# A change to a kernel

A Trainium2 kernel in raw Bass. Each change is traced through the code before it is run; then its result is given, and at the end why.

## The inputs

From the reference program:

~~~python
kernel_name = 'mk_xattn_ffn_d2_seqx_r4_88db03'
~~~

The reference program's inputs, by name, type and shape:

~~~text
x: float32 [8, 512, 256]
ctx_1024: float32 [8, 512, 256]
mask_BxS2_bf1: bool [8, 512]
L0_xattn_Wq: float32 [256, 256]
L0_xattn_bq: float32 [256]
L0_xattn_Wk: float32 [256, 256]
L0_xattn_bk: float32 [256]
L0_xattn_Wv: float32 [256, 256]
L0_xattn_bv: float32 [256]
L0_xattn_Wo: float32 [256, 256]
L0_xattn_bo: float32 [256]
L0_ffn_gate_w: float32 [16, 256]
L0_ffn_e_bias: float32 [16]
L0_ffn_gate_proj: float32 [16, 128, 256]
L0_ffn_up_proj: float32 [16, 128, 256]
L0_ffn_down_proj: float32 [16, 256, 128]
L0_ffn_shared_gate_w: float32 [128, 256]
L0_ffn_shared_up_w: float32 [128, 256]
L0_ffn_shared_down_w: float32 [256, 128]
L1_xattn_gm: float32 [256]
L1_xattn_bm: float32 [256]
L1_xattn_gl: float32 [256]
L1_xattn_bl: float32 [256]
L1_xattn_Wq: float32 [256, 1024]
L1_xattn_Wk: float32 [256, 1024]
L1_xattn_Wv: float32 [256, 1024]
L1_xattn_Wo: float32 [1024, 256]
L1_ffn_gate_w: float32 [8, 256]
L1_ffn_w_gate: float32 [8, 256, 352]
L1_ffn_w_up: float32 [8, 256, 352]
L1_ffn_w_down: float32 [8, 352, 256]
L1_ffn_sw_gate: float32 [256, 704]
L1_ffn_sw_up: float32 [256, 704]
L1_ffn_sw_down: float32 [704, 256]
~~~

## The kernel

This version passes the check below. Parts that the changes do not touch are left out, as marked.

~~~python
from contextlib import ExitStack
import concourse.bass as bass
from concourse import mybir
P = 128
B, S, D = 8, 512, 256
TPB = S // P
NT = B * TPB
DC = D // P
EPS = 1e-5
H0 = 16
HD0 = D // H0
STRIDE = 16
# ... lines 13 to 18 left out
H1, HD1 = 16, 64
INNER = H1 * HD1
KEYS = 2 * S
NKT = KEYS // P
SCALE1 = HD1 ** -0.5
NPAIR = H1 // 2
NQUAD = H1 // 4
# ... lines 26 to 37 left out
HI, LO = 0, 1
PASSES = [(LO, HI), (HI, LO), (HI, HI)]
# ... lines 40 to 42 left out
    def done(self, instruction, by=1):
# ... lines 44 to 49 left out
    def sb(name, shape, dt=F32):
        return ctx.enter_context(nc.sbuf_tensor(name, shape, dt))
# ... lines 52 to 65 left out
def ln_vector(dve, s, n, src, st, mv, ve, rs, dst):
# ... lines 67 to 78 left out
    for t in range(TPB):
        dve.tensor_scalar(dst(t), src(t), mv[:, t, 0:1], rs[:, t:t + 1], ALU.subtract,
                          ALU.mult).then_inc(s["xhat"], 1)
# ... lines 82 to 92 left out
def layer0_attention(nc, io, res, ident):
    with ExitStack() as ctx:
        sb, ps, sem = scope(nc, ctx)
        xT = sb("a_xT", [P, DC, B * S])
        cT = sb("a_cT", [P, DC, B * S])
        with ExitStack() as inner:
# ... lines 99 to 111 left out
            x_turned, c_turned, x_out, c_out = (sem1(f"a_{n}") for n in ("x_turned", "c_turned", "x_out", "c_out"))
            with nc.Block() as block:
# ... lines 114 to 139 left out
                def _(dve):
# ... lines 141 to 146 left out
                    def emit(b, i, k):
# ... lines 148 to 150 left out
                        dve.tensor_copy(xT[:, :, bass.ds(b * S, S)], px[k][:, :, :]).then_inc(x_out, 1)
# ... lines 152 to 154 left out
                def _(act):
                    for k in range(2):
                        act.copy(ahead[:, 2 + k:3 + k], ident[:, 0:1]).then_inc(c_out, 1)
                    def emit(b, i, k):
# ... lines 159 to 161 left out
                        act.copy(cT[:, :, bass.ds(b * S, S)], pc[k][:, :, :]).then_inc(c_out, 1)
# ... lines 163 to 183 left out
        with ExitStack() as inner:
            sb2, ps2, sem2 = scope(nc, inner)
            w = {n: sb2(f"a_w{n}", [P, DC, D]) for n in "qkvo"}
            bias = {n: sb2(f"a_b{n}", [P, DC]) for n in "qkv"}
            bqs = sb2("a_bqs", [P, DC])
            bo = sb2("a_bo", [P, D])
            own = sb2("a_own", [P, S // 2])
# ... lines 191 to 195 left out
            pr = sb2("a_pr", [P, 2, S])
# ... lines 197 to 199 left out
            PT = sb2("a_PT", [P, 4, S])
            OT = sb2("a_OT", [P, DC, S])
# ... lines 202 to 204 left out
            mrow = sb2("a_mrow", [B, KEYS], F32R)
# ... lines 206 to 208 left out
            pT = ps2("a_pT", [P, 2, S])
            (w_in, own_ready, bqs_ready, k_done, k_ready, v_done, v_ready, vk_turned, vk_ready, q_done, q_ready,
             s_done, max_ready, shifted, exp_ready, sum_ready, rcp_ready, probs_ready, p_turned, p_ready, pv_done,
             o_ready, y_done, y_added, biased) = (sem2("a_" + n) for n in (
# ... lines 213 to 220 stand in the diff
                @block.sync
                def _(sp):
                    for n in "qkvo":
                        sp.dma_start(w[n][:, :, :], io[f"w{n}0"]).then_inc(w_in, 16)
                    for n in "qkv":
                        sp.dma_start(bias[n][:, :], io[f"b{n}0"]).then_inc(w_in, 16)
# ... lines 227 to 232 stand in the diff
                    pool.wait_ge(own_ready, 1)
                    v = own[:, :].rearrange("p (h j) -> p h j", j=KPH)
                    pool.affine_select(out=v, in_=v, compare_op=ALU.is_ge, fill=0.0, base=0,
                                       pattern=[[-HD0, H0 // 2], [0, KPH]], channel_multiplier=1).then_inc(own_ready, 1)
# ... lines 237 to 240 left out
                    for b in range(B):
                        r = res[:, b * TPB:(b + 1) * TPB, :]
                        pool.tensor_tensor(r, r, bo[:, :].rearrange("p (o d) -> p o d", o=1).to_broadcast([P, TPB, D]),
                                           ALU.add).then_inc(biased, 1)
                    pool.dma_start(m8[:, :], io["mask"]).then_inc(m_in, 16)
                    pool.wait_ge(m_in, 16)
                    pool.memset(mrow[:, S:KEYS].bitcast(F32), 0.0).then_inc(m_ready, 1)
                    pool.tensor_scalar(mrow[:, 0:S].rearrange("b (h j) -> b j h", j=KPH),
                                       m8[:, :].rearrange("b (j h) -> b j h", h=STRIDE), -1.0, MASKED, ALU.add, ALU.mult
                                       ).then_inc(m_ready, 1)
                    pool.wait_ge(m_ready, 2)
                    pool.dma_start(io["mask_bias"], mrow[:, :].bitcast(F32)).then_inc(m_out, 16)
                    pool.wait_ge(wr_in, 48)
                    for q in range(NQUAD):
                        hi = wq[:, HI, :, :, :].rearrange("p w c n -> p (w c) n")
                        src = wr[:, :, :, q * 256:(q + 1) * 256].rearrange("p w c n -> p (w c) n")
                        if q:
                            pool.wait_ge(wq_out, 16 * q)
                        pool.tensor_copy(hi, src).then_inc(wq_hi, 1)
                        pool.wait_ge(wq_hi, q + 1)
                        pool.tensor_tensor(wq[:, LO, :, :, :].rearrange("p w c n -> p (w c) n"), src, hi.bitcast(F32),
                                           ALU.subtract).then_inc(wq_lo, 1)
                        pool.wait_ge(wq_lo, q + 1)
                        pool.dma_start(io["w_split"][q].rearrange("p a w c n -> p (a w c n)"),
                                       wq[:, :, :, :, :].rearrange("p a w c n -> p (a w c n)").bitcast(F32)
                                       ).then_inc(wq_out, 16)
                    pool.wait_ge(m_out, 16)
                    pool.wait_ge(wq_out, 16 * NQUAD)
                @block.tensor
                def _(pe):
# ... lines 271 to 297 left out
                    def scores(b, k, qt):
# ... lines 299 to 306 left out
                        last.then_inc(s_done, 1)
# ... lines 308 to 363 left out
                def _(dve):
# ... lines 365 to 370 left out
                    def keys_values(b, m, done, ready, n, out):
# ... lines 372 to 374 left out
                        for c in range(DC):
                            dve.scalar_tensor_tensor(out[:, c, :], pKV[:, m, c * 256:(c + 1) * 256],
                                                     bias[n][:, c:c + 1], own[:, :], ALU.add,
                                                     ALU.mult).then_inc(ready, 1)
                    def shift(b, qt):
                        n, k = TPB * b + qt + 1, qt % 2
                        dve.wait_ge(s_done, n)
                        dve.tensor_reduce(mx[:, k, :], heads(pS[:, k, :]), AX.X, ALU.max).then_inc(max_ready, 1)
                        dve.wait_ge(max_ready, n)
                        dve.tensor_tensor(heads(sc[:, k, :]), heads(pS[:, k, :]), each(mx[:, k, :]),
                                          ALU.subtract).then_inc(shifted, 1)
# ... lines 386 to 469 left out
def moe_routes(nc, io, res, ident, XH, Wt, tag, E, route, rows=None):
    with ExitStack() as ctx:
        sb, ps, sem = scope(nc, ctx)
# ... lines 473 to 475 left out
        st = sb(f"{tag}_st", [P, TPB, 6])
# ... lines 477 to 562 left out
def chosen(dve, c, v, E, top, beats, rank, sel):
    v3, r3 = (x.rearrange("p (g e) -> p g e", e=E) for x in (v, rank))
# ... lines 565 to 590 left out
    n = c.done(dve.tensor_tensor(Wt[:, :, 0:E], sel.rearrange("p (t e) -> p t e", e=E), over(tot, E, "last"),
                                 ALU.mult))
# ... lines 593 to 624 left out
        n = c.done(dve.tensor_tensor(g, g, over(gsel[:, :], PG0, "last"), ALU.mult))
# ... lines 626 to 640 left out
def moe_experts(nc, io, res, ident, XH, Wt, tag, NX, F, source=None, skip=0, column=0, beside=Nothing()):
# ... lines 642 to 649 left out
    with ExitStack() as ctx:
        sb, ps, sem = scope(nc, ctx)
# ... lines 652 to 685 left out
        with nc.Block() as block:
# ... lines 687 to 752 left out
            def _(act):
                def split(e, j):
                    act.wait_ge(d_done, e * UPE - UPE + AHEAD if not isinstance(e, int) or e > 1 else AHEAD)
                    act.wait_ge(raw_gu_in, 16 * (e + 1))
                    for m, (out, raw) in enumerate(pieces(j)):
                        if m == 1:
                            act.wait_ge(raw_d_in, 16 * nsplit * (e + 1))
                        act.copy(out[:, HI, :], raw).then_inc(w_hi, 1)
# ... lines 761 to 775 left out
            def _(pool):
                for k in range(AHEAD):
                    pool.memset(ahead[:, k:k + 1], 0.0).then_inc(lo_done, 1)
                def split(e, j):
                    for m, (out, raw) in enumerate(pieces(j)):
                        pool.wait_ge(w_hi, NW * e + m + 1)
                        pool.tensor_tensor(out[:, LO, :], raw, out[:, HI, :].bitcast(F32), ALU.subtract
                                           ).then_inc(w_lo, 1)
# ... lines 784 to 797 left out
            def _(dve):
# ... lines 799 to 802 left out
                def mult(e, j, u):
# ... lines 804 to 829 left out
        sb, ps, sem = scope(nc, ctx)
# ... lines 831 to 834 left out
def route1(nc, io, sb, sem, pl, Wt, logits_done, tag, picked, slots_dram):
# ... lines 836 to 840 left out
    shifted, exp_done, steps = (sem(f"{tag}_{n}") for n in ("shifted", "exp_done", "steps"))
# ... lines 842 to 858 left out
        dve.tensor_tensor(by_token, pl[:, :, :], over(tot[:, :], E1, "last"), ALU.subtract).then_inc(shifted, 1)
# ... lines 860 to 864 left out
        n = c.done(dve.tensor_tensor(by_token, by_token, over(tot[:, :], E1, "last"), ALU.mult))
# ... lines 866 to 878 left out
def layer1_plan(nc, picked, Wt, slot, wk, bexp):
    TE = NT * E1
    with ExitStack() as ctx:
        sb, ps, sem = scope(nc, ctx)
# ... lines 883 to 897 left out
        with nc.Block() as block:
# ... lines 899 to 912 left out
            def _(dve):
# ... lines 914 to 925 left out
                step(dve.tensor_tensor(more, over(total, NT, "last"), over(thr[:, :], E1, "ahead"), ALU.is_gt))
# ... lines 927 to 939 left out
                n_ = prefix(dve, c, cnt, cnt2, E1, lambda a, i, j: v3(a)[:, :, i:j])
# ... lines 941 to 950 left out
        self.rows, self.slot, self.xslots, self.sent = rows, slot, xslots, 0
# ... lines 952 to 965 left out
        self.res, self.slot, self.wk, self.yslots = res, slot, wk, yslots
# ... lines 967 to 1006 left out
def layer1_blocks(nc, io, ident, bexp, xslots, yslots):
    with ExitStack() as ctx:
        sb, ps, sem = scope(nc, ctx)
# ... lines 1010 to 1039 left out
        with nc.Block() as block:
# ... lines 1041 to 1106 left out
            def _(act):
# ... lines 1108 to 1116 left out
                def emit(j, i, k):
# ... lines 1118 to 1124 left out
                    if within(j, 2, NBLK + 1):
# ... lines 1126 to 1128 left out
                        act.copy(y[:, k, :], pY[:, :]).then_inc(y_ready, 1)
                for_blocks(act, emit)
            @block.vector
            def _(dve):
                def emit(j, i, k):
                    if within(j, 0, NBLK - 1):
# ... lines 1135 to 1137 left out
                        dve.tensor_tensor(h[:, k, :], sg[:, k, :], pU[k][:, :], ALU.mult).then_inc(h_ready, 1)
# ... lines 1139 to 1146 left out
def layer1_ffn(nc, io, res, ident):
    xslots = nc.dram_tensor("x_slots", (NBLK * P, D), F32, kind="Internal").ap()
    yslots = nc.dram_tensor("y_slots", (NBLK * P, D), F32, kind="Internal").ap()
    with ExitStack() as ctx:
        sb, ps, sem = scope(nc, ctx)
        Wt = sb("m1_Wt", [P, NT, E1 + NS1])
        XH = sb("m1_XH", [P, 2, DC, B * S], F32R)
        slot = sb("m1_slot", [P, TOPK1, NT], mybir.dt.uint32)
        wk = sb("m1_wk", [P, TOPK1, NT])
        bexp = sb("m1_bexp", [P, NBLK], mybir.dt.int32)
        with ExitStack() as inner:
# ... lines 1158 to 1163 left out
            moe_experts(nc, io, res, ident, XH, Wt, "ea", 1, F1, "e1", 0, E1, Dispatch(sem1, rows, slot, xslots))
        layer1_blocks(nc, io, ident, bexp, xslots, yslots)
        moe_experts(nc, io, res, ident, XH, Wt, "eb", 1, F1, "e1", 1, E1 + 1,
                    Combine(sb, sem, res, slot, wk, yslots, io["out"]))
def layer1_keys_in(nc, io, res, ident, kv):
    with ExitStack() as ctx:
        sb, ps, sem = scope(nc, ctx)
        cin = sb("c_cin", [P, 2, TPB, D])
        xh = sb("c_xh", [P, 2, 2, TPB, D])
        st = sb("c_st", [P, 2, TPB, 6])
# ... lines 1174 to 1184 left out
        with nc.Block() as block:
# ... lines 1186 to 1207 left out
            def _(pool):
                def emit(b, i, k):
                    for m in range(2):
                        pool.wait_ge(y_hi, 2 * b + m + 1)
                        pool.tensor_tensor(ys[:, k, m, LO, :, :], yf[:, k, m, :, :],
                                           ys[:, k, m, HI, :, :].bitcast(F32), ALU.subtract).then_inc(y_lo, 1)
                for_batches(pool, emit)
            @block.scalar
            def _(act):
# ... lines 1217 to 1219 left out
                def emit(b, i, k):
# ... lines 1221 to 1227 left out
                    for m in range(2):
                        act.wait_ge(turned, 2 * b + m + 1)
                        for c in range(DC):
                            act.activation(yf[:, k, m, c, :], px[k][m][:, c, :], ACT.Identity,
                                           bias=gb[:, m, 1, c:c + 1], scale=gb[:, m, 0, c:c + 1]).then_inc(y_done, 1)
                        act.wait_ge(y_done, DC * (2 * b + m + 1))
                        act.copy(ys[:, k, m, HI, :, :], yf[:, k, m, :, :]).then_inc(y_hi, 1)
                for_batches(act, emit)
            @block.vector
            def _(dve):
                def normalise(b, i, k):
# ... lines 1239 to 1259 left out
                    for m in range(2):
                        for t in range(TPB):
                            dve.tensor_scalar(xh[:, k, m, t, :], src[m](t), mv[:, m, t, 0:1], rs[:, m, t:t + 1],
                                              ALU.subtract, ALU.mult).then_inc(xhat, 1)
# ... lines 1264 to 1270 left out
            def _(pe):
                def emit(b, i, k):
# ... lines 1273 to 1275 left out
                    for m in range(2):
                        for t in range(TPB):
                            for c in range(DC):
                                last = pe.transpose(px[k][m][:, c, t * P:(t + 1) * P],
                                                    xh[:, k, m, t, c * P:(c + 1) * P], ident[:, :])
# ... lines 1281 to 1290 stand in the diff
class Step:
    def __init__(self, g, parity, by2, b=None, batch_half=None, off=None):
        self.g, self.parity, self.by2, self.b, self.batch_half, self.off = g, parity, by2, b, batch_half, off
NSTEP = B * NPAIR
def split(u):
    kind = u.rstrip("0123456789")
    return kind, int(u[len(kind):] or 0)
def present(kind, st):
    if not isinstance(st.g, int):
# ... lines 1300 to 1306 stand in the diff
    return st.g < NSTEP
PROLOGUE = "Q KK VV0 VV1 S0 S1 S2 S3 S4 S5 S6 S7 N".split()
def order(st):
    units = PROLOGUE if isinstance(st.g, int) and st.g == -1 else WHOLE[st.parity]
    return [split(u) for u in units if present(split(u)[0], st)]
def slot_of(st, unit):
    units = [split(u) for u in (PROLOGUE if isinstance(st.g, int) and st.g == -1 else WHOLE[st.parity])]
    return [u for u in units if u[0] in SLOTTED].index(unit) % SLOTS
def step_before(st):
    if isinstance(st.g, int) and st.g <= 1:
        return {-1: None, 0: Step(-1, 1, None), 1: Step(0, 0, 0, 0, 0, 0)}[st.g]
    return Step(st.g - 1, 1 - st.parity, st.by2 if st.parity else st.by2 - 1)
# ... lines 1319 to 1322 left out
    earlier = [(st, u) for u in reversed(here[:here.index(unit)])]
# ... lines 1324 to 1334 left out
def use(st, kind):
    if isinstance(st.g, int) and st.g == -1:
        before = 0
    elif isinstance(st.g, int) and st.g == 0:
        before = 1
    elif isinstance(st.g, int) and st.g == NSTEP:
        before = 3 * NSTEP - 1
    else:
        before = 3 * st.g
    return before + bank_uses(st).index(kind) + 1
def for_steps(eng, emit, unroll_halves=False):
    emit(Step(-1, 1, None))
    emit(Step(0, 0, 0, 0, 0, 0))
    def four(b, h):
        for off in range(1, 5):
            emit(Step(8 * b + 4 * h + off, off % 2, 4 * b + 2 * h + off // 2, b, h, off))
# ... lines 1351 to 1354 left out
        else:
            with eng.Fori(0, 2) as h:
                four(b, h)
    four(B - 1, 0)
# ... lines 1359 to 1370 stand in the diff
        biased = sb("d_biased", [P, 2, S])
        turn = sb("d_turn", [P, 2])
        V = [sb(f"d_V{k}", [P, NKT, 256]) for k in range(2)]
        pr = sb("d_pr", [P, NKT, 2, S])
# ... lines 1375 to 1402 stand in the diff
            return slots[slot_of(st, (kind, n))]
        def values_before(st):
            return 0 if isinstance(st.g, int) and st.g == -1 else 2 * st.by2 + 2
        def pair(st):
            if isinstance(st.g, int) and st.g == -1:
                return 0, 0, 0
            return (st.parity + 1) % 2, st.g + 1, st.by2 + (1 if st.parity else 0)
        with nc.Block() as block:
            @block.sync
# ... lines 1412 to 1425 stand in the diff
                    if "KK" in (kind for kind, _ in order(st)):
                        if first or st.off == 0:
                            bb = 0
                        elif st.batch_half == 1 and st.off >= 3:
# ... lines 1430 to 1440 stand in the diff
                                     ).partition_broadcast(P)).then_inc(mask_in[j], 16)
                    for what, _ in order(st):
                        if what == "KK" and not first and not st.parity:
                            sp.wait_ge(kk_done, gp + 1)
                            sp.wait_ge(bank_done, use(st, "Q"))
                            if st.off:
                                k = 1 if st.off == 2 else 0
                                nq = (2 * st.batch_half + (3 if st.off == 2 else 4)) % NQUAD
                                if not (isinstance(st.g, int) and st.g >= NSTEP - 4):
                                    sp.dma_start(W[k][:, :, :, :, :].bitcast(F32), wsp[nq]).then_inc(w_in[k], 16)
                                if st.batch_half == 1 and st.off == 2 and not isinstance(st.b, int):
                                    sp.dma_start(kv[:, :, :, :].bitcast(F32), kv_d[bass.ds(st.b + 1, 1)].rearrange(
                                        "b p a c n -> (b p) a c n")).then_inc(kv_in, 16)
                            else:
                                sp.dma_start(W[0][:, :, :, :, :].bitcast(F32), wsp[2]).then_inc(w_in[0], 16)
                for_steps(sp, emit, unroll_halves=True)
            @block.tensor
            def _(pe):
                pe.wait_ge(set_up, SET_UP)
                def emit(st):
                    first = isinstance(st.g, int) and st.g == -1
                    j, gp, by2 = pair(st)
                    T = None if first else NKT * st.g
                    q = st.parity
                    def bank(kind):
                        n = use(st, kind)
                        if not (isinstance(n, int) and n == 1):
                            pe.wait_ge(bank_read, n - 1)
                    def slot_free(kind, n=0):
                        for s, (k_, m) in slot_before(st, (kind, n)):
                            if k_ == "ST":
                                pe.wait_ge(exp_done, NKT * s.g + m + 1)
                            elif k_ == "S":
                                pe.wait_ge(max_done, MAXES * pair(s)[1] + maxes_before(m + 1))
                            elif k_ == "KK":
                                pe.wait_ge(k_lo, pair(s)[1] + 1)
                            elif k_ == "VV":
                                pe.wait_ge(v_read, values_before(s) + m + 1)
# ... lines 1479 to 1492 left out
                    def outputs(par, s, tt, vb):
                        pe.wait_ge(exp_done, tt + 1)
# ... lines 1495 to 1502 left out
                    for what, n in order(st):
                        if not first and st.off in (1, 3) and what == first_use and n == 0:
                            pe.wait_ge(w_in[wk], 16 * (2 * st.b + st.batch_half) + (16 if st.off == 1 else 32))
                            if st.off == 3:
                                pe.wait_ge(kv_in, 16 * (st.b + st.batch_half + 1))
                        if what == "KK":
# ... lines 1509 to 1511 left out
                            last.then_inc(kk_done, 1)
                        elif what == "Q":
                            bank(what)
                            if first:
                                pe.wait_ge(kv_in, 16)
                                pe.wait_ge(w_in[0], 16)
                            project(pm[:, :], 2, 1).then_inc(bank_done, 1)
                        elif what == "VV":
                            out = slot_free(what, n)
                            for t in range(4):
                                kt = 4 * n + t
                                for c in range(DC):
                                    for m, (xp, wp) in enumerate(PASSES):
                                        last = pe.matmul(out[:, t // 2, (t % 2) * 256:(t % 2 + 1) * 256],
                                                         kv[:, xp, c, kt * P:(kt + 1) * P], W[wk][:, wp, 1, c, :],
                                                         start=(c == 0 and m == 0),
                                                         stop=(c == DC - 1 and m == len(PASSES) - 1))
                            last.then_inc(v_done, 1)
                        elif what == "S":
                            m, qt = n // TPB, n % TPB
                            if n == 0:
                                pe.wait_ge(q_hi, gp + 1)
                                pe.wait_ge(k_hi, gp + 1)
                            out = slot_free(what, n)
                            for h in range(2):
                                last = pe.matmul(out[:, h, :], QH[j][own[h], qt * P:(qt + 1) * P],
# ... lines 1538 to 1546 stand in the diff
                                last = pe.matmul(pm[:, qt * P:(qt + 1) * P], nm[:, q, qt, :], identr[:, :], start=True,
                                                 stop=True)
                            last.then_inc(bank_done, 1)
# ... lines 1550 to 1563 stand in the diff
                            if n == 0:
                                pe.wait_ge(o_copied, st.g + 1)
                            outputs(q, n, T + n, vb_now)
                        elif what == "den":
                            bank(what)
                            pe.wait_ge(acc_done, 7 * st.g + 7)
                            for h in range(2):
                                last = pe.matmul(pm[own[h], :], ones[:, :], acc[:, 1 - q, h, :],
# ... lines 1572 to 1595 stand in the diff
                            act.copy(KH[j][:, :].rearrange("p (a n) -> p a n", a=2), slot(st, what)[:, :, :]
                                     ).then_inc(k_hi, 1)
                        elif what == "Q":
                            act.wait_ge(bank_done, use(st, what))
                            if not (isinstance(st.g, int) and st.g <= 0):
                                act.wait_ge(st_done, NKT * st.g)
                            act.mul(QH[j][:, :], pm[:, :], SCALE1).then_inc(q_hi, 1)
                        elif what == "VV":
                            vb = 0 if first else {1: 1, 3: 0}[st.off]
                            act.wait_ge(v_done, values_before(st) + n + 1)
                            if not first:
                                act.wait_ge(pv_done, NKT * st.g + PT)
                            act.copy(V[vb][:, 4 * n:4 * n + 4, :].rearrange("p (a t) n -> p a (t n)", a=2),
                                     slot(st, what, n)[:, :, :]).then_inc(v_read, 1)
                        elif what == "M":
                            act.wait_ge(bank_done, use(st, what))
                            act.copy(QM[:, :], pm[:, :]).then_inc(bank_read, 1)
                        elif what == "den":
                            act.wait_ge(bank_done, use(st, what))
                            act.wait_ge(ot_done, st.g + 1)
# ... lines 1616 to 1626 stand in the diff
                            act.copy(osb[:, q, :], pO[:, :]).then_inc(o_copied, 1)
                for_steps(act, emit)
            @block.vector
            def _(dve):
# ... lines 1631 to 1641 stand in the diff
                                              ALU.subtract).then_inc(k_lo, 1)
                        elif what == "Q":
                            dve.wait_ge(q_hi, gp + 1)
                            dve.scalar_tensor_tensor(QL[j][:, :], pm[:, :], SCALE1, QH[j][:, :].bitcast(F32), ALU.mult,
                                                     ALU.subtract).then_inc(bank_read, 1)
                        elif what == "S":
                            m, qt = n // TPB, n % TPB
# ... lines 1649 to 1655 stand in the diff
                                        dve.wait_ge(max_done, MAXES * gp + 2 * n + h - 1)
                                    elif not (isinstance(gp, int) and gp == 0):
                                        dve.wait_ge(max_done, MAXES * gp)
                                    dve.memset(turn[:, h:h + 1], 0.0)
                                    dve.tensor_tensor_reduce(biased[:, h, :], out[:, h, :], masked[j][:, :], -1.0,
                                                             MASKED, ALU.add, ALU.min,
                                                             nm2[:, j, h * TPB + qt, m:m + 1]).then_inc(max_done, 1)
                            else:
# ... lines 1664 to 1669 stand in the diff
                            dve.tensor_tensor(columns, halves[:, :, :, 0], halves[:, :, :, 1], ALU.min
                                              ).then_inc(max_done, 1)
                        elif what == "r":
                            if n == 0:
                                dve.wait_ge(bank_read, use(st, "den"))
                            quarter = slice(n * P, (n + 1) * P)
                            dve.reciprocal(rb[:, quarter], rb[:, quarter]).then_inc(r_done, 1)
# ... lines 1677 to 1683 stand in the diff
                            r = res[:, bass.ds(TPB * st.b, TPB), :].rearrange("p (a t) d -> p a (t d)", a=2)
                            dve.tensor_tensor(r, r, slot(st, what)[:, :, :], ALU.add).then_inc(y_added, 1)
# ... lines 1686 to 1699 stand in the diff
                    if isinstance(st.g, int) and st.g in (-1, NSTEP):
                        return
                    q = st.parity
                    for s in range(1, NKT):
                        T = NKT * st.g + s
                        pool.wait_ge(exp_done, T + 1)
                        if s == 1:
                            if not (isinstance(st.g, int) and st.g < 2):
                                pool.wait_ge(bank_done, use(step_before(st), "den"))
                            a = pr[:, 0, :, :]
                        else:
                            pool.wait_ge(acc_done, 7 * st.g + s - 1 + 7)
                            a = acc[:, q, :, :]
                        pool.tensor_tensor(acc[:, q, :, :], a, pr[:, s % PT, :, :], ALU.add).then_inc(acc_done, 1)
                for_steps(pool, emit)
# ... lines 1715 to 1727 stand in the diff
            def _(pool):
                pool.memset(ident[:, :], 0.0).then_inc(id_ready, 1)
                pool.wait_ge(id_ready, 1)
                pool.affine_select(out=ident[:, :], in_=ident[:, :], compare_op=ALU.not_equal, fill=1.0, base=0,
                                   pattern=[[-1, P]], channel_multiplier=1).then_inc(id_ready, 1)
        io["out"] = out
        io["w_split"] = nc.dram_tensor("w_split", (NQUAD, P, 2, 3, DC, 256), F32, kind="Internal").ap()
        io["mask_bias"] = nc.dram_tensor("mask_bias", (B, KEYS), F32, kind="Internal").ap()
        for phase in PHASES:
            phase(nc, io, res, ident)
# ... lines 1738 to 1745 left out
def _widths(w):
    return w.reshape(D, NS1, F1).transpose(1, 2, 0)
# ... lines 1748 to 1772 left out
def kernel(**inputs):
# ... lines 1774 to 1778 left out
    arrays, io = {}, {}
    for name, a in laid_out(_np, {k: _np.asarray(v) for k, v in inputs.items()}).items():
        arrays[f"in_{name}_dram"] = a
        io[name] = nc.dram_tensor(f"in_{name}_dram", a.shape, _mybir.dt.from_np(a.dtype), kind="ExternalInput").ap()
# ... lines 1783 to 1786 left out
~~~

## The check

Each version is built for the chip and then run in the instruction-level simulator with its race detector on. The run must end, and the outputs must be finite and agree with the reference within bounds. A version can fail by a data race, a semaphore race, a deadlock, NaN or inf, wrong values, a read of memory that it has not written, or a refusal by the build. The simulator fills memory that was never written with NaN and refuses most reads of bytes that still belong to an earlier tile.

## Change 1, to the kernel above

~~~diff
--- before.py
+++ after.py
@@ -213,8 +213,8 @@
                  "w_in own_ready bqs_ready k_done k_ready v_done v_ready vk_turned vk_ready q_done q_ready s_done "
                  "max_ready shifted exp_ready sum_ready rcp_ready probs_ready p_turned p_ready pv_done o_ready "
                  "y_done y_added biased").split())
-            wr_in, m_in, m_ready, wq_hi, wq_lo, wq_out, m_out = (sem2("a_" + n) for n in (
-                "wr_in m_in m_ready wq_hi wq_lo wq_out m_out").split())
+            wr_in, m_in, m_ready, wq_hi, wq_lo, wq_out, m_out, col_in = (sem2("a_" + n) for n in (
+                "wr_in m_in m_ready wq_hi wq_lo wq_out m_out col_in").split())
             def known(b, *values):
                 return isinstance(b, int) and b in values
             with nc.Block() as block:
@@ -227,6 +227,10 @@
                     sp.dma_start(bo[:, :], io["bo0"].partition_broadcast(P)).then_inc(w_in, 16)
                     for m, n in enumerate("kvq"):
                         sp.dma_start(wr[:, m, :, :], io[f"w{n}1"]).then_inc(wr_in, 16)
+                    sp.wait_ge(m_out, 16)
+                    sp.dma_start(io["mask_col"][:, :], io["mask_bias"].rearrange("b (s p) -> p (b s)", p=P),
+                                 allow_slow_non_contiguous=True).then_inc(col_in, 16)
+                    sp.wait_ge(col_in, 16)
                 @block.gpsimd
                 def _(pool):
                     pool.memset(own[:, :], 1.0).then_inc(own_ready, 1)
@@ -1281,10 +1285,10 @@
                         last.then_inc(turned, 1)
                 for_batches(pe, emit)
 WHOLE = (
-    """M KK Q ST0 ST1 ST2 S0 S1 PV0 PV1 S2 ST3 S3 den PV2 PV3 S4 ST4 r0 ST5 r1 r2 ST6 ST7 S5 PV4 r3 PV5 PV6 PV7 O
-       S6 S7 YY N""".split(),
-    """Q KK M VV0 den S0 ST0 ST1 S1 ST2 ST3 ST4 ST5 ST6 r0 ST7 r1 r2 S2 r3 PV0 PV1 PV2 PV3 S3 S4 S5 PV4 PV5 PV6 PV7
-       S6 S7 VV1 N O YY""".split())
+    """M KK Q ST0 ST1 ST2 S0 S1 PV0 PV1 S2 ST3 S3 den PV2 PV3 r0 S4 ST4 r1 ST5 r2 r3 ST6 ST7 oh S5 ol PV4 PV5
+       PV6 PV7 O S6 S7 YY N""".split(),
+    """Q KK M VV0 den S0 ST0 ST1 S1 ST2 ST3 ST4 ST5 ST6 r0 ST7 r1 r2 S2 r3 PV0 PV1 PV2 PV3 oh S3 ol S4 S5 PV4 PV5
+       PV6 PV7 S6 S7 VV1 N O YY""".split())
 BANK = ("M", "Q", "den")
 SLOTS = 3
 SLOTTED = ("ST", "S", "KK", "VV", "YY")
@@ -1300,7 +1304,7 @@
         return True
     if st.g == -1:
         return kind in ("Q", "KK", "VV", "S", "N")
-    if kind in ("den", "r", "YY"):
+    if kind in ("den", "r", "oh", "ol", "YY"):
         return st.g > 0
     if kind in ("Q", "KK", "VV", "S", "N"):
         return st.g < NSTEP - 1
@@ -1359,12 +1363,13 @@
     for off in range(1, 4):
         emit(Step(NSTEP - 4 + off, off % 2, NSTEP // 2 - 2 + off // 2, B - 1, 1, off))
     emit(Step(NSTEP, 0, NSTEP // 2, B - 1, 1, 4))
-def layer1_pairs(nc, io, res, ident, kv_d, wsp, mb):
+def layer1_pairs(nc, io, res, ident, kv_d, wsp, mb, mask_col):
     with ExitStack() as ctx:
         sb, ps, sem = scope(nc, ctx)
         kv = sb("d_kv", [P, 2, DC, KEYS], F32R)
         W = [sb(f"d_W{k}", [P, 2, 3, DC, 256], F32R) for k in range(2)]
-        KH, KL, KM = ([sb(f"d_{n}{j}", [P, KEYS], F32R) for j in range(2)] for n in ("KH", "KL", "KM"))
+        KH, KL = ([sb(f"d_{n}{j}", [P, KEYS], F32R) for j in range(2)] for n in ("KH", "KL"))
+        first_row = sb("d_first_row", [P, P], F32R)
         QH, QL = ([sb(f"d_{n}{j}", [P, S], F32R) for j in range(2)] for n in ("QH", "QL"))
         QM = sb("d_QM", [P, S], F32R)
         masked = [sb(f"d_masked{j}", [P, S]) for j in range(2)]
@@ -1375,28 +1380,29 @@
         acc = sb("d_acc", [P, 2, 2, S])
         osb = sb("d_osb", [P, 2, S])
         rb = sb("d_rb", [P, S])
-        OT = sb("d_OT", [P, 2, S])
-        Wo = sb("d_Wo", [P, NPAIR, D])
+        OT = sb("d_OT", [P, S])
+        OS = sb("d_OS", [P, 2, S], F32R)
+        Wo = sb("d_Wo", [P, NPAIR, 2, D], F32R)
         nm2 = sb("d_nm2", [P, 2, 8, 2])
         nm = sb("d_nm", [P, 2, TPB, P], F32R)
         identr = sb("d_identr", [P, P], F32R)
         ones = sb("d_ones", [P, HD1])
-        onerow = sb("d_onerow", [1, KEYS], F32R)
+        key_bias = sb("d_key_bias", [P, 2, NKT])
         ahead = sb("d_ahead", [P, 8])
         slots = [ps(f"d_p{k}", [P, 2, S]) for k in range(SLOTS)]
         pO = ps("d_pO", [P, S])
         pm = ps("d_pm", [P, S])
-        (set_up, set_rows, wo_in, kv_in, bank_done, bank_read, kk_done, k_hi, k_lo, q_hi, v_done, v_read, s_done,
+        (set_up, wo_in, wo_hi, wo_lo, bias_ready, ot_hi, ot_lo, kv_in, bank_done, bank_read, kk_done, k_hi, k_lo, q_hi, v_done, v_read, s_done,
          max_done, st_done, exp_done, pv_done, acc_done, o_copied, ot_done, r_done, y_done, y_added) = (
              sem("d_" + n) for n in (
-                 "set_up set_rows wo_in kv_in bank_done bank_read kk_done k_hi k_lo q_hi v_done v_read s_done "
+                 "set_up wo_in wo_hi wo_lo bias_ready ot_hi ot_lo kv_in bank_done bank_read kk_done k_hi k_lo q_hi v_done v_read s_done "
                  "max_done st_done exp_done pv_done acc_done o_copied ot_done r_done y_done y_added").split())
         w_in = [sem(f"d_w_in{k}") for k in range(2)]
         mask_in = [sem(f"d_mask_in{k}") for k in range(2)]
         own = (slice(0, HD1), slice(HD1, P))
         PT = NKT
         MAXES = 3 * TPB + 1
-        SET_UP = 8
+        SET_UP = 6
         def maxes_before(n):
             return 2 * n if n <= TPB else TPB + n
         def slot(st, kind, n=0):
@@ -1412,14 +1418,8 @@
             def _(sp):
                 sp.dma_start(kv[:, :, :, :].bitcast(F32), kv_d[0]).then_inc(kv_in, 16)
                 sp.dma_start(W[0][:, :, :, :, :].bitcast(F32), wsp[0]).then_inc(w_in[0], 16)
-                sp.wait_ge(set_up, SET_UP)
-                for j in range(2):
-                    for h in range(2):
-                        sp.dma_start(KM[j][h * HD1:h * HD1 + 1, :].bitcast(F32), onerow[:, :].bitcast(F32)
-                                     ).then_inc(set_rows, 16)
-                sp.wait_ge(set_rows, 4 * 16)
+                sp.dma_start(V[1][:, :, :], io["wo1"]).then_inc(wo_in, 16)
                 sp.dma_start(W[1][:, :, :, :, :].bitcast(F32), wsp[1]).then_inc(w_in[1], 16)
-                sp.dma_start(Wo[:, :, :], io["wo1"]).then_inc(wo_in, 16)
                 def emit(st):
                     j, gp, by2 = pair(st)
                     first = isinstance(st.g, int) and st.g == -1
@@ -1430,11 +1430,6 @@
                             bb = st.b + 1
                         else:
                             bb = st.b
-                        if not first and not (isinstance(st.g, int) and st.g == 0):
-                            sp.wait_ge(st_done, NKT * st.g)
-                        for h in range(2):
-                            sp.dma_start(KM[j][h * HD1 + 1:h * HD1 + 2, :].bitcast(F32),
-                                         mb[bass.ds(bb, 1), :]).then_inc(mask_in[j], 16)
                         if not first and not (isinstance(st.g, int) and st.g == 0):
                             sp.wait_ge(max_done, MAXES * st.g)
                         sp.dma_start(masked[j][:, :], mb[bass.ds(bb, 1), 0:S].rearrange("o n -> (o n)"
@@ -1538,9 +1533,6 @@
                                                  KH[j][own[h], m * S:(m + 1) * S], start=True, stop=True)
                             last.then_inc(s_done, 1)
                         elif what == "M":
-                            if isinstance(st.g, int) and st.g == 0:
-                                pe.wait_ge(wo_in, 16)
-                                pe.wait_ge(set_rows, 4 * 16)
                             bank(what)
                             pe.wait_ge(max_done, MAXES * st.g + MAXES)
                             for qt in range(TPB):
@@ -1550,14 +1542,15 @@
                         elif what == "ST":
                             s = n
                             if s == 0:
+                                pe.wait_ge(k_lo, st.g + 1)
                                 pe.wait_ge(bank_read, use(st, "M"))
-                                pe.wait_ge(mask_in[q], 48 * st.by2 + 48)
-                                pe.wait_ge(k_lo, st.g + 1)
                             out = slot_free(what, n)
-                            terms = [(KM[q], QM), (KL[q], QH[q]), (KH[q], QL[q]), (KH[q], QH[q])]
+                            keys = slice(s * P, (s + 1) * P)
+                            terms = [(first_row[:, :], QM), (KL[q][:, keys], QH[q]), (KH[q][:, keys], QL[q]),
+                                     (KH[q][:, keys], QH[q])]
                             for i, (k_, q_) in enumerate(terms):
                                 for h in range(2):
-                                    last = pe.matmul(out[:, h, :], k_[own[h], s * P:(s + 1) * P],
+                                    last = pe.matmul(out[:, h, :], k_[own[h], :],
                                                      q_[own[h], :], start=(i == 0), stop=(i == len(terms) - 1))
                             last.then_inc(st_done, 1)
                         elif what == "PV":
@@ -1572,24 +1565,35 @@
                                                  start=True, stop=True, skip_group_check=True)
                             last.then_inc(bank_done, 1)
                         elif what == "YY":
-                            pe.wait_ge(ot_done, st.g + 2)
+                            if isinstance(st.g, int) and st.g == 1:
+                                pe.wait_ge(wo_lo, 1)
+                            pe.wait_ge(ot_lo, st.g)
                             out = slot_free(what)
-                            wo = Wo[:, bass.ds(4 * st.batch_half + st.off - 1, 1), :].rearrange("p a d -> p (a d)")
+                            wo = Wo[:, bass.ds(4 * st.batch_half + st.off - 1, 1), :, :].rearrange(
+                                "p a w d -> p (a w) d")
                             for t in range(TPB):
-                                last = pe.matmul(out[:, t // 2, (t % 2) * D:(t % 2 + 1) * D],
-                                                 OT[:, 1 - q, t * P:(t + 1) * P], wo, start=True, stop=True)
+                                for n_, (op, wp) in enumerate(PASSES):
+                                    last = pe.matmul(out[:, t // 2, (t % 2) * D:(t % 2 + 1) * D],
+                                                     OS[:, op, t * P:(t + 1) * P], wo[:, wp, :],
+                                                     start=(n_ == 0), stop=(n_ == len(PASSES) - 1))
                             last.then_inc(y_done, 1)
                 for_steps(pe, emit)
             @block.scalar
             def _(act):
                 act.copy(ahead[:, 2:3], ident[:, 0:1]).then_inc(o_copied, 1)
                 act.copy(identr[:, :], ident[:, :]).then_inc(set_up, 1)
+                act.wait_ge(wo_in, 16)
+                act.copy(Wo[:, :, HI, :], V[1][:, :, :]).then_inc(wo_hi, 1)
+                act.wait_ge(wo_lo, 1)
                 def emit(st):
                     first = isinstance(st.g, int) and st.g == -1
                     j, gp, by2 = pair(st)
                     q = st.parity
                     for what, n in order(st):
-                        if what == "KK":
+                        if what == "oh":
+                            act.wait_ge(ot_done, st.g + 2)
+                            act.copy(OS[:, HI, :], OT[:, :]).then_inc(ot_hi, 1)
+                        elif what == "KK":
                             act.wait_ge(kk_done, gp + 1)
                             if not (isinstance(st.g, int) and st.g <= 0):
                                 act.wait_ge(st_done, NKT * st.g)
@@ -1616,11 +1620,13 @@
                             act.copy(rb[:, :], pm[:, :]).then_inc(bank_read, 1)
                         elif what == "ST":
                             T = NKT * st.g + n
+                            if n == 0:
+                                act.wait_ge(bias_ready, st.g + 1)
                             act.wait_ge(st_done, T + 1)
                             act.wait_ge(pv_done, T + 1)
                             act.wait_ge(acc_done, 7 * st.g + max(n, 1))
-                            act.activation(pr[:, n % PT, :, :], slot(st, what, n)[:, :, :], ACT.Exp
-                                           ).then_inc(exp_done, 1)
+                            act.activation(pr[:, n % PT, :, :], slot(st, what, n)[:, :, :], ACT.Exp,
+                                           bias=key_bias[:, q, n:n + 1]).then_inc(exp_done, 1)
                         elif what == "O":
                             act.wait_ge(pv_done, NKT * st.g + NKT + PT)
                             act.wait_ge(ot_done, st.g + 1)
@@ -1631,11 +1637,19 @@
                 for k in range(2):
                     dve.memset(ahead[:, 3 + k:4 + k], 0.0).then_inc(ot_done, 1)
                 dve.memset(ahead[:, 5:6], 0.0).then_inc(y_added, 1)
+                dve.wait_ge(wo_hi, 1)
+                dve.tensor_tensor(Wo[:, :, LO, :], V[1][:, :, :], Wo[:, :, HI, :].bitcast(F32),
+                                  ALU.subtract).then_inc(wo_lo, 1)
                 def emit(st):
                     j, gp, by2 = pair(st)
+                    first = isinstance(st.g, int) and st.g == -1
                     q = st.parity
                     for what, n in order(st):
-                        if what == "KK":
+                        if what == "ol":
+                            dve.wait_ge(ot_hi, st.g)
+                            dve.tensor_tensor(OS[:, LO, :], OT[:, :], OS[:, HI, :].bitcast(F32), ALU.subtract
+                                              ).then_inc(ot_lo, 1)
+                        elif what == "KK":
                             dve.wait_ge(k_hi, gp + 1)
                             dve.tensor_tensor(KL[j][:, :].rearrange("p (a n) -> p a n", a=2), slot(st, what)[:, :, :],
                                               KH[j][:, :].rearrange("p (a n) -> p a n", a=2).bitcast(F32),
@@ -1649,7 +1663,7 @@
                             out = slot(st, what, n)
                             dve.wait_ge(s_done, NKT * gp + n + 1)
                             if n == 0:
-                                dve.wait_ge(mask_in[j], 48 * by2 + 48)
+                                dve.wait_ge(mask_in[j], 16 * by2 + 16)
                             if m == 0:
                                 for h in range(2):
                                     if n:
@@ -1664,6 +1678,12 @@
                                 both = nm2[:, j, :, m].rearrange("p (o t) -> p o t", o=2)[:, :, qt]
                                 dve.tensor_reduce(both, out[:, :, :], AX.X, ALU.max, negate=True).then_inc(max_done, 1)
                         elif what == "N":
+                            if first or st.off == 0:
+                                bb = 0
+                            else:
+                                bb = st.b + st.batch_half if st.off >= 3 else st.b
+                            dve.tensor_copy(key_bias[:, j, :], mask_col[:, bass.ds(NKT * bb, NKT)]
+                                            ).then_inc(bias_ready, 1)
                             dve.wait_ge(max_done, MAXES * gp + MAXES - 1)
                             halves = nm2[:, j, :, :].rearrange("p (o t) m -> p o t m", o=2)
                             columns = nm[:, j, :, :].rearrange("p t (o c) -> p o t c", c=HD1)[:, :, :, 0]
@@ -1677,7 +1697,7 @@
                             if n == TPB - 1:
                                 dve.wait_ge(r_done, TPB * st.g)
                                 dve.wait_ge(o_copied, st.g + 1)
-                                dve.tensor_tensor(OT[:, 1 - q, :], osb[:, 1 - q, :], rb[:, :], ALU.mult
+                                dve.tensor_tensor(OT[:, :], osb[:, 1 - q, :], rb[:, :], ALU.mult
                                                   ).then_inc(ot_done, 1)
                         elif what == "YY":
                             dve.wait_ge(y_done, st.g)
@@ -1686,14 +1706,13 @@
                 for_steps(dve, emit)
             @block.gpsimd
             def _(pool):
-                for j in range(2):
-                    pool.memset(KM[j][:, :].bitcast(F32), 0.0).then_inc(set_up, 1)
-                pool.memset(onerow[:, :].bitcast(F32), 1.0).then_inc(set_up, 1)
+                pool.memset(first_row[:, :].bitcast(F32), 0.0).then_inc(set_up, 1)
                 pool.memset(nm[:, :, :, :].bitcast(F32), 0.0).then_inc(set_up, 1)
                 pool.memset(ones[:, :], 1.0).then_inc(set_up, 1)
-                pool.wait_ge(set_up, SET_UP - 2)
-                for c in (1, HD1 + 1):
-                    pool.memset(nm[:, :, :, c:c + 1].bitcast(F32), 1.0).then_inc(set_up, 1)
+                pool.wait_ge(set_up, 4)
+                for c in (0, HD1):
+                    pool.memset(first_row[c:c + 1, :].bitcast(F32), 1.0).then_inc(set_up, 1)
+                pool.wait_ge(set_up, SET_UP)
                 pool.memset(ahead[:, 6:7], 0.0).then_inc(pv_done, PT)
                 pool.memset(ahead[:, 7:8], 0.0).then_inc(acc_done, 7)
                 def emit(st):
@@ -1715,13 +1734,14 @@
 def layer1_attention(nc, io, res, ident):
     kv = nc.dram_tensor("kv_split", (B, P, 2, DC, KEYS), F32, kind="Internal").ap()
     layer1_keys_in(nc, io, res, ident, kv)
-    layer1_pairs(nc, io, res, ident, kv, io["w_split"], io["mask_bias"])
+    layer1_pairs(nc, io, res, ident, kv, io["w_split"], io["mask_bias"], io["mask_col"])
 PHASES = [layer0_attention, layer0_ffn, layer1_attention, layer1_ffn]
 def network(nc, io, out):
     with ExitStack() as ctx:
         sb, ps, sem = scope(nc, ctx)
         res = sb("res", [P, NT, D])
         ident = sb("ident", [P, P])
+        io["mask_col"] = sb("mask_col", [P, B * NKT])
         id_ready = sem("id_ready")
         with nc.Block() as block:
             @block.gpsimd
~~~

### Trace

1. The hunks, in order.
- a. `layer0_attention` gains semaphore `col_in`.
- b. SP waits `m_out`, copies DRAM `mask_bias` into the new SBUF `mask_col` and waits `col_in`.
- c. `WHOLE` and `present` gain units `oh` and `ol`; the `r` units move.
- d. `KM` and `onerow` go. `first_row`, `OS` and `key_bias` are new. `OT` becomes one buffer, `Wo` becomes `[P, NPAIR, 2, D]` F32R, and `SET_UP` becomes 6.
- e. SP loads `wo1` into `V[1]` (`wo_in`); the `KM` loads, `set_rows` and the `st_done` wait go.
- f. PE: `M` loses two waits; `ST` uses `first_row` and loses `mask_in`; `YY` runs three passes on `OS` and `Wo`, waiting `wo_lo` and `ot_lo`.
- g. ACT writes `Wo` HI, waits `wo_lo`, writes `OS` HI in `oh`, and gives `Exp` the bias `key_bias` behind `bias_ready`.
- h. DVE writes `Wo` LO, `OS` LO and `key_bias`; the `mask_in` count drops to 16 per load; `r3` writes the single `OT`.
- i. Pool builds `first_row`. `network` allocates `mask_col` as `[P, B * NKT]`.

2. Is `mask_col` written before it is read? The DMA follows `sp.wait_ge(m_out, 16)`, the completion of the `mask_bias` store, and SP ends on `col_in` 16, two phases before the first read. The source `p (b s)` has steps 1024 and 128 with 8 values of `s`, so it merges to 128 x 64, matching the tile. Both sides are F32. Column `8b + s` holds keys `128s + p`, which is the partition layout of `ST` tile `s`.

3. `set_up` count. Increments: `identr` (ACT), three pool memsets, then two row memsets, 6 in all, equal to `SET_UP`. `pool.wait_ge(set_up, 4)` can be met only by the first four, since the last two are issued after it. Rows 0 and 64 of `first_row` are 1, and `QM` rows 0 and 64 carry the `nm` columns 0 and 64, so the first term still gives the shift. The `first_row` slice `[own[h], :]` is 64 x 128, like the key slices.

4. `V[1]` as staging. The shape `[P, 8, 256]` matches `Wo[:, :, HI, :]`. ACT copies after `wo_in` 16, DVE subtracts after `wo_hi` 1, and ACT stops at `act.wait_ge(wo_lo, 1)` before any `VV` write; the first write to `V[1]` is at `off == 1`. None of these waits depends on PE, so no cycle forms. `YY` at g = 1 waits `wo_lo` 1, which covers both halves of `Wo`.

5. `mask_in`. Each load formerly added 16 + 16 + 16 and now adds 16. For g = -1, j = 0, by2 = 0, wait 16; g = 0 gives j = 1, wait 16; g = 1 gives j = 0, by2 = 1, wait 32. The counts agree. The removed SP `st_done` wait guarded only `KM`; `masked` keeps its `max_done` wait.

6. `key_bias`. `N` of step g writes half j = (parity + 1) % 2 and raises `bias_ready` to g + 2; `ST0` of step g + 1 waits g + 2. The previous readers of that half are the `Exp`s of step g - 1. At g = 1, DVE `r3` waits `o_copied` 2, raised by `O` of step 0, which ACT issues after `pv_done` 16, and `PV7` waited `exp_done` 8. `r3` precedes `N` in both orders, so the overwrite is ordered. At g = 0 half 1 has no earlier reader. Batch index: `off = 3` of half 1 is g = 8b + 7 and prepares step 8b + 8, batch b + 1, as `st.b + st.batch_half` gives. At g = 63 `N` is absent, so column 64 is never reached.

7. `oh` writes `OS` HI; the earlier reader is PE `YY` of step g - 1. The only wait in `oh` is `act.wait_ge(ot_done, st.g + 2)`. `ot_done` starts at 2 and `r3` of step g raises it to g + 2. On DVE, `YY` of step g - 1 runs `dve.wait_ge(y_done, st.g)` for its own step and precedes `r3` of step g in both orders. So `y_done` g - 1, then `r3`, then `ot_done`, then `oh`: the PE reads are complete. `ol` stands behind the same DVE wait and behind `ot_hi` g. PE `YY` waits `ot_lo` g, which implies `ot_hi` g. For g = 1 the values are 3, 1, 1; for g = 64 they are 66, 64, 64. This chain holds throughout.

8. The single `OT`: `r3` of step g overwrites what `oh` and `ol` of step g - 1 read. The ACT read is covered, because `ol` waited `ot_hi` g - 1. The `ol` read is on DVE itself, and DVE never waits `ot_lo` directly. Is there an indirect order? `ol(g-1)` raises `ot_lo`, PE `YY(g-1)` waits it and raises `y_done` g - 1, and DVE `YY(g-1)` waits that value before `r3(g)`. Tracing g = 2: `ol(1)`, `ot_lo` 1, `y_done` 1, DVE `YY(1)`, `r3(2)`. The write follows the completed read.

9. Cycles from the new order. Parity 0 on ACT: `ST7`, `oh`, `O`. `oh` needs `r3`, which needs `den` on ACT (earlier) and `O(g-1)`. DVE runs `S3 r0 S4 r1 r2 r3 S5 ol S6 S7 YY N`; `S4` on PE precedes `ST4`, and `ol` needs `oh`, which needs `ST7`. In slot terms `ST7` is three slotted units after `ST4` in the run `S4 ST4 ST5 ST6 ST7`, and `ST6` follows `S4`, whose reduction precedes `ol`. `S6` and `S7` on PE need nothing from `ol`. Parity 1: `oh` follows `ST7` on ACT and precedes `VV1` and `O`; `r3` follows `S2` on DVE, and PE's `S2` takes the slot of `ST5`. `ol` follows `S3`, whose slot was that of `ST6`. ACT `ST0` needs `N(g-1)`, which in parity 1 precedes `YY` and in parity 0 needs only `y_done` g - 1. The slotted sequence is unchanged. Every wait points backward.

10. `YY` accumulation. Tiles t = 0, 1 share one bank and t = 2, 3 the next. The Trainium skill, "PSUM — Partial Sum Buffer", states that a starting matmul clears the written-bits of the bank but not its data. Each group of three passes closes before the next starts, so tile 0's finished sum survives. The moving size is 256. Both operands are F32R, written by ACT and DVE with F32R outputs; DVE reads HI through `bitcast(F32)`. The index `4 * batch_half + off - 1` runs 0 to 7 as before, with a register offset on `wo` as before.

11. Values. The mask term formerly came through `KM` row 1 times the ones row of `QM`; it is now the per-partition bias of `Exp`, the same sum. `nm` columns 1 and 65 stay 0 and meet zero rows of `first_row`.

12. Space per partition. Removed: `KM` 8192, `onerow` 4096, half of `OT` 2048, total 14336 bytes. Added: `Wo` 8192, `OS` 4096, `first_row` 512, `key_bias` 64, `mask_col` 256, total 13120. This phase shrinks by 1216 bytes. Other phases grow by 256 bytes; their allocations are left out. Semaphores grow by five net here and one in layer 0.

13. Weighing. No printed line yields a fault. The riskiest new access is the overwrite of single-buffered `OT` and `OS`, closed by `dve.wait_ge(y_done, st.g)` ahead of the next `r3` and by `act.wait_ge(ot_done, st.g + 2)`. Residual risks are a build refusal over the strided mask DMA or space, and an ordering in left-out lines. The forecast is that the version passes.

Verdict before the run: it passes the check (chance of passing: 77 in 100).

### Result

The version passed the check. It also gave the right result on a Trainium2 chip.

## Why change 1 passed

A near version failed with a data race:

~~~text
RaceCondition: Serialization hazard (Pool instruction with Q7 core 0 writing SBUF partitions 64-79 then Pool instruction with Q7 core 4 writing SBUF partitions 64-79): the earlier instruction is Pool instruction #278 and engine Pool is only synchronized with Pool instructions through #276 when the current instruction issues; two Q7 cores both reading, or both writing, the same 16 SBUF partitions at the same time can corrupt data and hang the Pool engine (seen on trn2 hardware). Make the Pool engine wait for the earlier instruction's completion before it issues the current one.
Earlier instruction:
[cut]
~~~

From that version to this one:

~~~diff
--- before.py
+++ after.py
@@ -1543,6 +1543,6 @@
                             s = n
                             if s == 0:
+                                pe.wait_ge(k_lo, st.g + 1)
                                 pe.wait_ge(bank_read, use(st, "M"))
-                                pe.wait_ge(k_lo, st.g + 1)
                             out = slot_free(what, n)
                             keys = slice(s * P, (s + 1) * P)
@@ -1713,4 +1713,5 @@
                 for c in (0, HD1):
                     pool.memset(first_row[c:c + 1, :].bitcast(F32), 1.0).then_inc(set_up, 1)
+                pool.wait_ge(set_up, SET_UP)
                 pool.memset(ahead[:, 6:7], 0.0).then_inc(pv_done, PT)
                 pool.memset(ahead[:, 7:8], 0.0).then_inc(acc_done, 7)
~~~

The tightest place was the Pool set-up. The change added memsets of one partition, `first_row[c:c + 1, :]` for `c in (0, HD1)`, and the next Pool instruction, `pool.memset(ahead[:, 6:7], 0.0)`, covers all 128 partitions. `pool.wait_ge(set_up, SET_UP)` stands between them and passes at 6, after both row memsets complete.

The near version lacked that wait. Its message has Q7 core 0 and then core 4 writing partitions 64-79, with Pool synchronized only through #276 and #278 the earlier instruction. The pair is not named. Likely #276 is the `ones` memset, covered by `pool.wait_ge(set_up, 4)`, #278 the memset of row 64, and the later one the `ahead` memset.

The deciding rule comes from the message: two cores must not write the same 16 partitions at once; here the tiles even differ. The Trainium skill, "GPSIMD Engine Reference", states that consecutive Pool instructions are no barrier between cores.

Before the change the `ahead` memset followed full-height memsets of `nm`, so each partition group likely kept one core. The near version on a chip: not run.

The trace in hindsight. The pass was forecast without testing the line that the near version shows to matter. Step 3 counted `set_up` to 6 correctly but never examined `pool.wait_ge(set_up, SET_UP)` or the `ahead` memset after the row memsets. Steps 6 to 8, on `key_bias`, `OS` and `OT`, hold on recount, though step 7 omits `ol` of step g - 1, which also reads `OS` HI and which the same chain covers.

Step 4, "`YY` at g = 1 waits `wo_lo` 1", does not hold for the printed loop: `for_steps(pe, emit)` takes the branch `with eng.Fori(0, 2) as h`, so there `st.g` is no Python integer and `isinstance(st.g, int) and st.g == 1` emits no wait. The order still holds, because ACT waits `wo_lo` 1 before its `oh`, `ol` waits `ot_hi`, and `YY` waits `ot_lo`.

Step 9, "needs only `y_done` g - 1", is short rather than wrong where step g - 1 has `YY` and `ol` (g - 1 > 0): on DVE that `N` also stands behind the `ot_hi` wait of `ol` and the `s_done` waits of `S6` and `S7`, but PE's `YY` follows `S6` and `S7` and waits `ot_lo`, so `y_done` g - 1 implies them. Step 12, "five net here", is false: five added, `set_rows` removed, four net.

Step 12 left other phases' space to left-out lines. The result settles that doubt, the strided mask DMA and the unseen ordering.

To carry over. When a change adds a Pool write to a few partitions that start above partition 0, check that a wait or an explicit drain stands between that write and the next Pool instruction in which another Q7 core writes those 16 partitions, in any tile.
